# Residual add moved to an accumulating DMA, layer-norm statistics deferred by one step, and two side tiles per batch instead of one

A Trainium2 kernel in raw Bass, reviewed for correctness before it was run.

## The reference

~~~python
import numpy as np
import jax
import jax.numpy as jnp
def _softmax(x, axis=-1):
    return jax.nn.softmax(x, axis=axis)
def _gelu(x):
    return jax.nn.gelu(x, approximate=True)
def _silu(x):
    return jax.nn.silu(x)
def _sigmoid(x):
    return jax.nn.sigmoid(x)
def _layernorm(x, axis=-1, eps=1e-05):
    m = jnp.mean(x, axis=axis, keepdims=True)
    v = jnp.var(x, axis=axis, keepdims=True)
    return (x - m) / jnp.sqrt(v + eps)
def _scatter_add(tgt, idx, src, axis=0):
    return tgt.at[idx].add(src)
def _segment_sum(src, seg, n):
    return jax.ops.segment_sum(src, seg, n)
kernel_name = 'mk_adj_resnorm_d1_adj_r2_79a59b'
def setup_inputs(seed: int=0):
    np.random.seed(seed)
    _w = jnp.asarray
    def _rec_inputs():
        import jax
        import jax.numpy as jnp
        _gk = jax.random.key(seed)
        x = -0.0005963 + 1.001 * jax.random.normal(jax.random.fold_in(_gk, 1), (16, 512, 384), jnp.float32)
        _a = jax.random.bernoulli(jax.random.fold_in(_gk, 2), 0.03125, (16, 512, 512))
        _a = jnp.logical_or(_a, jnp.swapaxes(_a, -1, -2))
        _a = jnp.logical_or(_a, jnp.eye(512, dtype=bool))
        adj = _a
        return (x, adj)
    x, adj = _rec_inputs()
    def _L0_gnn_setup():
        import jax, jax.numpy as jnp
        import numpy as np
        ATT_HEAD = 12
        IN_DIM = 384
        OUT_DIM = IN_DIM // ATT_HEAD
        LEAKY_ALPHA = 0.2
        B, N = (8, 256)
        key = jax.random.key(seed)
        ks = jax.random.split(key, 8)
        feat_in = jax.random.normal(ks[0], (B, N, IN_DIM), dtype=jnp.float32)
        adj = jax.random.randint(ks[1], (B, N, N), 0, 2) > 0
        lim_W = float(np.sqrt(6.0 / (IN_DIM + OUT_DIM)))
        W = jax.random.uniform(ks[2], (ATT_HEAD, IN_DIM, OUT_DIM), minval=-lim_W, maxval=lim_W, dtype=jnp.float32)
        b = jnp.zeros((OUT_DIM,), dtype=jnp.float32)
        lim_w = float(np.sqrt(6.0 / (OUT_DIM + 1)))
        w_src = jax.random.uniform(ks[3], (ATT_HEAD, OUT_DIM, 1), minval=-lim_w, maxval=lim_w, dtype=jnp.float32)
        w_dst = jax.random.uniform(ks[4], (ATT_HEAD, OUT_DIM, 1), minval=-lim_w, maxval=lim_w, dtype=jnp.float32)
        std_H = float(np.sqrt(2.0 / (IN_DIM + IN_DIM)))
        H_w = jax.random.normal(ks[5], (IN_DIM, IN_DIM), dtype=jnp.float32) * std_H
        H_b = jax.random.normal(ks[6], (IN_DIM,), dtype=jnp.float32) * 0.01
        return {'feat_in': feat_in, 'adj': adj, 'W': W, 'b': b, 'w_src': w_src, 'w_dst': w_dst, 'H_w': H_w, 'H_b': H_b}
    _L0_gnn_all = _L0_gnn_setup()
    _L0_gnn_in = {k: v for k, v in _L0_gnn_all.items() if k in ('W', 'b', 'w_src', 'w_dst', 'H_w', 'H_b')}
    del _L0_gnn_all
    return {'x': x, 'adj': adj, 'L0_gnn_W': _L0_gnn_in['W'], 'L0_gnn_b': _L0_gnn_in['b'], 'L0_gnn_w_src': _L0_gnn_in['w_src'], 'L0_gnn_w_dst': _L0_gnn_in['w_dst'], 'L0_gnn_H_w': _L0_gnn_in['H_w'], 'L0_gnn_H_b': _L0_gnn_in['H_b']}
def reference(x, adj, L0_gnn_W, L0_gnn_b, L0_gnn_w_src, L0_gnn_w_dst, L0_gnn_H_w, L0_gnn_H_b):
    import jax
    import jax.numpy as jnp
    def _L0_gnn_ref(feat_in, adj, W, b, w_src, w_dst, H_w, H_b):
        import jax, jax.numpy as jnp
        import numpy as np
        ATT_HEAD = 12
        IN_DIM = 384
        OUT_DIM = IN_DIM // ATT_HEAD
        LEAKY_ALPHA = 0.2
        B, N = (8, 256)
        h = jnp.einsum('bnd,ade->bane', feat_in, W)
        th = jnp.tanh(h)
        attn_src = jnp.einsum('bane,aeo->bano', th, w_src)
        attn_dst = jnp.einsum('bane,aeo->bano', th, w_dst)
        attn = attn_src + jnp.swapaxes(attn_dst, 2, 3)
        attn = jnp.where(attn >= 0, attn, LEAKY_ALPHA * attn)
        mask = ~adj[:, None, :, :]
        attn = jnp.where(mask, jnp.float32(-999.0), attn)
        attn = jax.nn.softmax(attn, axis=-1)
        feat_out = jnp.einsum('banm,bame->bane', attn, h) + b
        feat_out = jnp.swapaxes(feat_out, 1, 2).reshape(feat_in.shape[0], feat_in.shape[1], -1)
        feat_out = jax.nn.elu(feat_out)
        gate = jax.nn.sigmoid(feat_in @ H_w.T + H_b)
        return gate * feat_out + (1.0 - gate) * feat_in
    x = _layernorm(x + _L0_gnn_ref(x, adj, L0_gnn_W, L0_gnn_b, L0_gnn_w_src, L0_gnn_w_dst, L0_gnn_H_w, L0_gnn_H_b), axis=-1)
    return x
_drawn_inputs = setup_inputs
def setup_inputs(seed=0):
    import zlib
    import numpy as np
    out = dict(_drawn_inputs(seed))
    spreads = {'L0_gnn_b': (0.0, 0.1)}
    factors = {'L0_gnn_H_b': 35.675}
    for name, (base, spread) in spreads.items():
        noise = np.random.default_rng([zlib.crc32(name.encode()), seed]).standard_normal(out[name].shape)
        drawn = base * np.exp(spread * noise) if base else spread * noise
        out[name] = jnp.asarray(drawn.astype(out[name].dtype))
    for name, factor in factors.items():
        out[name] = (out[name] * factor).astype(out[name].dtype)
    return out
~~~

## The kernel before

This version passed the check below.

Parts that the change does not touch are left out, as marked.

~~~python
import concourse.bass as bass
from concourse import mybir
from contextlib import ExitStack
F32 = mybir.dt.float32
F32R = mybir.dt.float32r
BF16 = mybir.dt.bfloat16
U8 = mybir.dt.uint8
U16 = mybir.dt.uint16
I32 = mybir.dt.int32
ALU = mybir.AluOpType
ACT = mybir.ActivationFunctionType
AX = mybir.AxisListType
P = 128
ALPHA = 0.2
EPS = 1e-5
TINY = 2.0 ** -90
LIFT = 2.0 ** 60
def gat_layernorm(nc, x, xT, adjT, W, HwT, w_rows, bias, H_b, out):
    B, N, D = x.shape
    E = bias.shape[1]
    H = D // E
    C = N // P
    KD = D // P
    HP = H // 2
    VW = 64
    SLOTS = 16
    SETUP = 12
    DVE_SETUP = 13
    WARM = 12
    VSLOTS = 3
    VB = 32
    SIDE = 1
    EW = 4 * H - SIDE
    assert N == 512 and H * E == D and B % 2 == 0
    ctx = ExitStack()
    with ctx:
        def sb(name, shape, dt=F32):
            return ctx.enter_context(nc.sbuf_tensor(name, shape, dt))
        def pb(name):
            return ctx.enter_context(nc.psum_tensor(name, [P, 512], F32))
        def sem(name):
            return ctx.enter_context(nc.semaphore(name))
        xT_in = sb("xT_in", [P, KD, N])
        xT_hi = sb("xT_hi", [P, 2, KD, N], F32R)
# ... lines 45 to 113 left out
        HG = [pb("hg0"), pb("hg1")]
        ADJ_WORDS = [ctx.enter_context(nc.psum_tensor(n, [P, 2, N // 2], I32)) for n in ("adj01", "adj23")]
        ADJ = [ADJ_WORDS[c // 2][:, c % 2].bitcast(U8).rearrange("p (n f) -> p n f", f=4)[:, :, 0:2] for c in range(C)]
        OUT = [pb("out_T0"), pb("out_T1")]
        TR = [pb("tr0"), pb("tr1")]
        G_BANK = [HG[0], HG[1], HG[1], HG[0]]
        G_BANK_LAST = [HG[0], HG[1], HG[0], HG[1]]
        d_max_T = HG[0][:, P:2 * P]
        d_max = HG[0][:, 2 * P:2 * P + H]
        mean_ps = HG[1][:, D:D + H // 4]
        mean_first_ps = TR[0][:, 0:H // 4]
        V_FIRST = [TR[0], HG[1]]
        names = """st_last ld_w ld_wg ld_cols ld_hb ld_xT ld_x ld_adj st_y st_v ld_v0 ld_v1 ld_v2 ld_b bias_first rows_first spread_first spread_copied
            pool_setup dve_setup adj_done gate_bias_split gate_bias_done
            w_hi_done w_lo_done xhi_done xlo_done h_done th_done thw_done thh_done sd_done hcopy_done g_done gate_done add_gate_bias tanh_done add_bias_done hb_sum_done hm_done
            scores mxT_done mxb_done exps_done v_turned vals_done
            ew_ready ew_free adj_side_done side_u side_scored side_ready outT_copied tr_done inv_done att_done
            out_bias_done x_forms_done gate1_done elu_exp_done elu_done mixed moments sums_done mean_done squares_done var_done rstd_done y_done ld_x_last rest_last_done exp_last_done elu_last_done y_early_done elu_late_done y_late_done stats_done last_y_done""".split()
        S = {n: sem(n) for n in names}
        ld_v = [S["ld_v0"], S["ld_v1"], S["ld_v2"]]
        NSC = 4
        NEX = 5
        EARLY = slice(0, 3 * VW)
        MIDDLE = slice(3 * VW, 5 * VW)
        FINAL = slice(5 * VW, D)
        def twos(tile):
            return tile.rearrange("p (n f) -> p n f", f=2)
# ... lines 141 to 147 left out
        v_rows = nc.dram_tensor("v_rows", [2, H, N], F32, kind="Internal").ap()
# ... lines 149 to 163 left out
        def _(sp):
# ... lines 165 to 189 left out
            def load_xT(b):
                sp.wait_ge(S["xhi_done"], C * b)
                sp.wait_ge(S["xlo_done"], C * b)
                sp.dma_start(xT_in[:], xT_v[b]).then_inc(S["ld_xT"], 16)
            def step(b, q, first, last, ahead=True):
# ... lines 195 to 199 left out
                    sp.dma_start(adj_in[:], adj_v[b + 1]).then_inc(S["ld_adj"], 16)
                if last:
                    sp.wait_ge(S["xhi_done"], C * B)
                    sp.wait_ge(S["xlo_done"], C * B)
                    sp.dma_start(x_last, x_v[b]).then_inc(S["ld_x_last"], 16)
                for j in range(VSLOTS, HP):
                    sp.wait_ge(S["ew_ready"], EW * b + 2 * C * (j - 2))
                    load_v(b, q, j)
                if last:
                    return
                if not first:
                    sp.wait_ge(S["x_forms_done"], b)
                    sp.wait_ge(S["mixed"], 3 * b + 3)
                sp.dma_start(x_in[:], x_v[b]).then_inc(S["ld_x"], 16)
                if not last:
                    store_v(b + 1, 1 - q)
                    sp.wait_ge(S["st_v"], 64 * b + 128)
                    for j in range(VSLOTS):
                        if j:
                            sp.wait_ge(S["ew_ready"], EW * b + min(2 * C * (j + 4), EW))
                        if j == VSLOTS - 1:
                            sp.wait_ge(S["side_scored"], 2 * SIDE * b + 2 * SIDE)
                        load_v(b + 1, 1 - q, j)
            def after():
                for c in range(2, C):
                    sp.wait_ge(S["last_y_done"], c - 1)
                    sp.dma_start(out_v[B - 1][:, c], y_last[:, c]).then_inc(S["st_last"], 16)
                sp.wait_ge(S["st_y"], 16 * B + 32)
                sp.wait_ge(S["st_last"], 32)
            program(sp, step, before, after)
        @block.gpsimd
        def _(pool):
            g = nc.gpsimd
            def before():
                g.sem_inc(S["mixed"], 3)
                g.memset(gate_bias_in, 0.0).then_inc(S["pool_setup"], 1)
                g.memset(ident[:], 0.0).then_inc(S["pool_setup"], 1)
                g.memset(mean_w[:], TINY / N).then_inc(S["pool_setup"], 1)
                g.memset(half[:], -0.5).then_inc(S["pool_setup"], 1)
                g.memset(minus1[:], -1.0).then_inc(S["pool_setup"], 1)
                g.memset(plus1[:], 1.0).then_inc(S["pool_setup"], 1)
                g.memset(quarter[:], 0.25).then_inc(S["pool_setup"], 1)
                g.memset(share[:], 1.0 / D).then_inc(S["pool_setup"], 1)
                g.memset(minus_share[:], -1.0 / D).then_inc(S["pool_setup"], 1)
                g.memset(eps[:], EPS / 4).then_inc(S["pool_setup"], 1)
                pool.wait_ge(S["pool_setup"], 10)
                g.affine_select(out=ident[:], in_=ident[:], compare_op=ALU.not_equal, fill=1.0, base=0,
# ... lines 247 to 251 left out
                for c in range(C):
                    split_low(1, 1, c)
            def weigh(b, c):
                pool.wait_ge(S["th_done"], C * b + c + 1)
                pool.wait_ge(S["sd_done"], C * b + c - 1)
                g.tensor_tensor(th_w[:, c % 2], th[:, c].unsqueeze(1).broadcast_to([P, 2, D]), score_w[:],
                                ALU.mult).then_inc(S["thw_done"], 1)
                pool.wait_ge(S["thw_done"], C * b + c + 1)
                if c == C - 1:
                    pool.wait_ge(S["hcopy_done"], C * b + C)
                t = th_w[:, c % 2].rearrange("p s (h e) -> p (s h) e", e=E)
                g.tensor_tensor(t[:, :, 0:E // 2], t[:, :, 0:E // 2], t[:, :, E // 2:E], ALU.add).then_inc(S["thh_done"], 1)
            def split_low(b, q, c):
                n = slice(c * P, (c + 1) * P)
                pool.wait_ge(S["xhi_done"], C * b + c + 1)
                g.tensor_tensor(xT_lo[:, q, :, n], xT_in[:, :, n], xT_hi[:, q, :, n].bitcast(F32),
                                ALU.subtract).then_inc(S["xlo_done"], 1)
            def add_bias(b):
                pool.dma_start(h_sb[:].rearrange("p c d -> p (c d)"), bias_rows, accum_op=ALU.add).then_inc(S["add_bias_done"], 16)
            def add_gate_bias(b):
                pool.dma_start(gate_tanh[:].rearrange("p c d -> p (c d)"), gate_bias_rows,
                               accum_op=ALU.add).then_inc(S["add_gate_bias"], 16)
            def add_rows(b, q):
                pool.wait_ge(S["add_bias_done"], 16 * b)
                g.tensor_tensor(hb_sum[:], h_sb[:, 0:2], h_sb[:, 2:4], ALU.add).then_inc(S["hb_sum_done"], 1)
                pool.wait_ge(S["hb_sum_done"], 2 * b - 1)
                if not isinstance(b, int) or b > 1:
                    pool.wait_ge(S["hm_done"], b - 1)
                g.tensor_tensor(hb_tot[:, q], hb_sum[:, 0], hb_sum[:, 1], ALU.add).then_inc(S["hb_sum_done"], 1)
            def values(b, q):
                if not isinstance(b, int) or b:
                    pool.wait_ge(S["add_bias_done"], 16 * b)
                pool.wait_ge(S["exps_done"], NEX * b + 5)
                for c in range(C):
# ... lines 286 to 288 left out
                    g.tensor_tensor(o[:, :, 0:E], h_sb[:, c].rearrange("p (h e) -> p h e", e=E),
                                    o[:, :, E:E + 1].broadcast_to([P, H, E]), ALU.mult).then_inc(S["vals_done"], 1)
            def side_tiles(b):
                pool.wait_ge(S["adj_side_done"], b + 1)
                pool.wait_ge(S["side_scored"], 2 * SIDE * b + 2 * SIDE)
                tiles = ew[:, SLOTS - SIDE:SLOTS, :]
                g.tensor_tensor(tiles, tiles, adj_side[:].unsqueeze(1).broadcast_to([P, SIDE, N]), ALU.mult).then_inc(S["side_ready"], 1)
            def subtract_x(b):
                pool.wait_ge(S["elu_done"], b + 1)
                pool.wait_ge(S["x_forms_done"], b + 1)
                g.tensor_tensor(ex[:], ex[:], x_plus1[:], ALU.subtract).then_inc(S["mixed"], 1)
            def mix(b):
                pool.wait_ge(S["gate1_done"], b + 1)
                pool.wait_ge(S["mixed"], 3 * b + 4)
                g.tensor_tensor(ex[:], gate[:], ex[:], ALU.mult).then_inc(S["mixed"], 1)
                pool.wait_ge(S["mixed"], 3 * b + 5)
                pool.wait_ge(S["st_y"], 16 * b + 16)
                g.tensor_tensor(y[:], x_in[:], ex[:], ALU.add).then_inc(S["mixed"], 1)
            def mean(b):
                pool.wait_ge(S["sums_done"], C * b + C)
                g.tensor_tensor(neg_mean[:], sums[:], minus_share[:], ALU.mult).then_inc(S["mean_done"], 1)
            def variance(b):
                pool.wait_ge(S["squares_done"], C * b + C)
                g.tensor_tensor(var[:], squares[:], share[:], ALU.mult).then_inc(S["var_done"], 1)
                pool.wait_ge(S["var_done"], 2 * b + 1)
                g.tensor_tensor(var[:], var[:], eps[:], ALU.add).then_inc(S["var_done"], 1)
                pool.wait_ge(S["var_done"], 2 * b + 2)
            def scale(b):
                g.tensor_tensor(rstd[:], var[:], half[:], ALU.pow).then_inc(S["rstd_done"], 1)
                pool.wait_ge(S["rstd_done"], 2 * b + 1)
                g.tensor_tensor(shift[:], neg_mean[:], rstd[:], ALU.mult).then_inc(S["rstd_done"], 1)
            def step_last(b, q):
                subtract_x(b - 1)
                mix(b - 1)
                pool.wait_ge(S["gate1_done"], B)
                pool.wait_ge(S["x_forms_done"], B)
                g.tensor_tensor(rest_last[:], gate[:], x_plus1[:], ALU.mult).then_inc(S["rest_last_done"], 1)
                mean(b - 1)
                pool.wait_ge(S["rest_last_done"], 1)
                g.tensor_tensor(rest_last[:], x_last, rest_last[:], ALU.subtract).then_inc(S["rest_last_done"], 1)
                side_tiles(b)
                y = y_last[:, :, EARLY]
                pool.wait_ge(S["exp_last_done"], 3)
                g.tensor_tensor(y, y, above_last[:, :, EARLY], ALU.add).then_inc(S["elu_last_done"], 1)
                pool.wait_ge(S["elu_last_done"], 1)
                g.tensor_tensor(y, y, gate[:, :, EARLY], ALU.mult).then_inc(S["y_early_done"], 1)
                pool.wait_ge(S["rest_last_done"], 2)
                pool.wait_ge(S["y_early_done"], 1)
                g.tensor_tensor(y, y, rest_last[:, :, EARLY], ALU.add).then_inc(S["y_early_done"], 1)
                variance(b - 1)
                scale(b - 1)
            def step(b, q, first, last, ahead=True):
                if last:
                    step_last(b, q)
                    return
                if not last:
                    for c in range(C):
                        weigh(b + 1, c)
                if not last:
                    add_bias(b + 1)
                if first:
                    pool.wait_ge(S["gate_bias_split"], 2)
                    g.tensor_tensor(gate_bias[:], gate_bias_in, gate_bias_off, ALU.subtract).then_inc(S["gate_bias_done"], 1)
                if not first:
                    subtract_x(b - 1)
                    mix(b - 1)
                if not last:
                    add_rows(b + 1, 1 - q)
                    values(b + 1, 1 - q)
                side_tiles(b)
                if not first:
                    mean(b - 1)
                if ahead:
                    for c in range(C):
                        if c == 0:
                            pool.wait_ge(S["gate_done"], C * b + C)
                        split_low(b + 2, q, c)
                else:
                    pool.wait_ge(S["gate_done"], C * b + C)
                add_gate_bias(b)
                if not first:
                    variance(b - 1)
                    scale(b - 1)
            def after():
                pool.wait_ge(S["moments"], C + 1)
                g.tensor_tensor(rstd[:], var[:], half[:], ALU.pow).then_inc(S["rstd_done"], 1)
                pool.wait_ge(S["moments"], C + 2)
                pool.wait_ge(S["rstd_done"], 2 * B - 1)
                g.tensor_tensor(shift[:], neg_mean[:], rstd[:], ALU.mult).then_inc(S["rstd_done"], 1)
            program(pool, step, before, after)
        @block.scalar
        def _(act):
            a = nc.scalar
            def before():
                act.wait_ge(S["ld_w"], 16)
                a.activation(w_hi[:, :, 0:D], w_in, ACT.Copy).then_inc(S["w_hi_done"], 1)
                for c in range(C):
                    split(0, 0, c)
# ... lines 387 to 402 left out
                act.wait_ge(S["gate_bias_split"], 1)
                a.activation(gate_bias_off, gate_bias_hi, ACT.Copy, scale=low_row[:, 0:1]).then_inc(S["gate_bias_split"], 1)
            def w_gate_high():
                act.wait_ge(S["ld_wg"], 16)
                a.activation(w_hi[:, :, D:2 * D], w_gate_in, ACT.Copy).then_inc(S["w_hi_done"], 1)
            def split(b, q, c):
                n = slice(c * P, (c + 1) * P)
                act.wait_ge(S["ld_xT"], 16 * b + 16)
                if not isinstance(b, int) or b > 1:
                    act.wait_ge(S["g_done"], C * (b - 2) + c + 1)
                a.activation(xT_hi[:, q, :, n], xT_in[:, :, n], ACT.Copy).then_inc(S["xhi_done"], 1)
            def features(b, c):
                act.wait_ge(S["h_done"], C * b + c + 1)
                if not isinstance(b, int) or b > 1:
                    act.wait_ge(S["vals_done"], C * b)
                if not isinstance(b, int) or b:
                    act.wait_ge(S["thw_done"], C * (b - 1) + c + 1)
                a.activation(th[:, c], feature_bank(b, c)[:, 0:D], ACT.Tanh).then_inc(S["th_done"], 1)
                if isinstance(b, int) and b == 1:
                    act.wait_ge(S["vals_done"], c + 1)
                    act.wait_ge(S["rows_first"], 2)
                a.activation(h_sb[:, c], feature_bank(b, c)[:, 0:D], ACT.Identity, bias=plus1[:, 0:1]).then_inc(S["hcopy_done"], 1)
            def gates(b, c):
                act.wait_ge(S["g_done"], C * b + c + 1)
                act.wait_ge(S["gate1_done"], b)
                a.activation(gate_tanh[:, c], G_BANK[c][:, 0:D], ACT.Copy).then_inc(S["gate_done"], 1)
            def gates_last(b, c):
                act.wait_ge(S["g_done"], C * b + c + 1)
                act.wait_ge(S["gate1_done"], b)
                a.activation(gate_tanh[:, c], G_BANK_LAST[c][:, 0:D], ACT.Tanh, scale=0.5).then_inc(S["gate_done"], 1)
            def exps(b, q):
                act.wait_ge(S["scores"], NSC * b + 3)
                a.activation(s_pos[:], s_rel[:], ACT.Relu).then_inc(S["exps_done"], 1)
                act.wait_ge(S["exps_done"], NEX * b + 1)
                act.wait_ge(S["v_turned"], b)
                a.activation(v[:, :, 0:H], s_pos[:], ACT.Exp, scale=ALPHA - 1).then_inc(S["exps_done"], 1)
                act.wait_ge(S["scores"], NSC * b + 4)
                a.activation(u[:, q], d_rel[:], ACT.Exp, scale=1 - ALPHA).then_inc(S["exps_done"], 1)
                act.wait_ge(S["exps_done"], NEX * b + 2)
                a.activation(s_pos[:], d_rel[:], ACT.Exp, scale=ALPHA).then_inc(S["exps_done"], 1)
                act.wait_ge(S["exps_done"], NEX * b + 4)
                a.activation(vals[:, q, :, :, E], s_pos[:], ACT.Copy, scale=LIFT).then_inc(S["exps_done"], 1)
            def side_tiles(b, q):
                act.wait_ge(S["side_ready"], b)
                for i in range(SIDE):
                    h = H - SIDE + i
                    a.activation(minus_u[:, i:i + 1], u[:, q, C - 1, h:h + 1], ACT.Copy, scale=-1.0).then_inc(S["side_u"], 1)
                act.wait_ge(ld_v[2], 32 * b + 32)
                act.wait_ge(S["ew_free"], 4 * H * b + 4 * H)
                act.wait_ge(S["side_u"], SIDE * b + SIDE)
                for i in range(SIDE):
                    k = 2 - SIDE + i
                    a.activation(ew[:, SLOTS - SIDE + i, :], v_all[:, 2, k], ACT.Relu, bias=minus_u[:, i:i + 1]).then_inc(S["side_scored"], 1)
                for i in range(SIDE):
                    h = H - SIDE + i
                    act.wait_ge(S["side_scored"], 2 * SIDE * b + i + 1)
                    a.activation(ew[:, SLOTS - SIDE + i, :], ew[:, SLOTS - SIDE + i, :], ACT.Identity,
                                 bias=u[:, q, C - 1, h:h + 1]).then_inc(S["side_scored"], 1)
            def adjacency(b, c):
                act.wait_ge(S["ld_adj"], 16 * b + 16)
                if not isinstance(b, int) or b:
                    act.wait_ge(S["ew_ready"], EW * b + (0 if c // 2 else SIDE - C))
                a.activation(ADJ_WORDS[c // 2][:, c % 2], adj_in[:, c].bitcast(U16), ACT.Copy).then_inc(S["adj_done"], 1)
            def adjacency_side(b):
# ... lines 467 to 469 left out
            def out_biases(b, q):
                act.wait_ge(S["hm_done"], b + 1)
                if not isinstance(b, int) or b > 1:
                    act.wait_ge(S["outT_copied"], HP * (b - 1))
                m = out_bias[:, q].rearrange("p (i s) -> p i s", s=2)
                for r in range(4):
                    rows = slice(VW * (r % 2), VW * (r % 2) + E)
                    means = mean_first_ps if isinstance(b, int) and b == 0 else mean_ps
                    a.activation(m[rows, :, r // 2], means[E * r:E * r + E, :], ACT.Copy).then_inc(S["out_bias_done"], 1)
            def copy_out(b, q, j):
                act.wait_ge(S["ew_free"], SLOTS + 4 * H * b + 8 * j + 8)
                if j > 1 or not isinstance(b, int) or b:
                    act.wait_ge(S["tr_done"], HP * b + j - 1)
                if j == 0:
                    act.wait_ge(S["out_bias_done"], 4 * b + 4)
                a.activation(att_T[:, j % 2], OUT[j % 2][:], ACT.Identity, bias=out_bias[:, q, j:j + 1]).then_inc(S["outT_copied"], 1)
            def x_forms(b):
                act.wait_ge(S["ld_x"], 16 * b + 16)
                act.wait_ge(S["mixed"], 3 * b + 3)
                a.activation(x_plus1[:], x_in[:], ACT.Identity, bias=plus1[:, 0:1]).then_inc(S["x_forms_done"], 1)
            def gate_quarter(b):
                if isinstance(b, int) and b == B - 1:
                    act.wait_ge(S["gate_done"], C * b + C)
                else:
                    gate_tanh_pass(b)
                gate_quarter_pass(b)
            def gate_tanh_pass(b):
                act.wait_ge(S["add_gate_bias"], 16 * b + 16)
                a.activation(gate_tanh[:], gate_tanh[:], ACT.Tanh, scale=0.5).then_inc(S["tanh_done"], 1)
            def gate_quarter_pass(b):
                if not isinstance(b, int) or b < B - 1:
                    act.wait_ge(S["tanh_done"], b + 1)
                act.wait_ge(S["mixed"], 3 * b + 2)
                a.activation(gate[:], gate_tanh[:], ACT.Identity, bias=quarter[:, 0:1], scale=0.25).then_inc(S["gate1_done"], 1)
            def elu_exp(b, q):
                act.wait_ge(S["att_done"], HP * b + HP)
                a.activation(ex[:], att[:, q], ACT.Exp, bias=minus1[:, 0:1]).then_inc(S["elu_exp_done"], 1)
            def row_sums(b):
                act.wait_ge(S["mixed"], 3 * b + 6)
                if not isinstance(b, int) or b:
                    act.wait_ge(S["squares_done"], C * b)
                for c in range(C):
                    if c > 1:
                        act.wait_ge(S["sums_done"], C * b + c - 1)
                    a.activation(scratch[:, c % 2], y[:, c], ACT.Copy, accum_out=sums[:, c:c + 1]).then_inc(S["sums_done"], 1)
            def row_squares(b, lo=0, hi=C):
                act.wait_ge(S["mean_done"], b + 1)
                for c in range(lo, hi):
                    if c > 1:
                        act.wait_ge(S["squares_done"], C * b + c - 1)
                    a.activation(scratch[:, c % 2], y[:, c], ACT.Square, bias=neg_mean[:, c:c + 1],
                                 accum_out=squares[:, c:c + 1]).then_inc(S["squares_done"], 1)
            def normalise(b, lo=0, hi=C):
                act.wait_ge(S["rstd_done"], 2 * b + 2)
                for c in range(lo, hi):
                    a.activation(y[:, c], y[:, c], ACT.Identity, bias=shift[:, c:c + 1],
                                 scale=rstd[:, c:c + 1]).then_inc(S["y_done"], 1)
                if hi < C:
                    return
                act.wait_ge(S["y_done"], C * b + C)
                act.dma_start(out_v[b], y[:]).then_inc(S["st_y"], 16)
            def step(b, q, first, last, ahead=True):
                if last:
                    step_last(b, q)
                    return
                if first:
                    step_first(b, q)
                    return
                features(b + 1, 0)
                if not isinstance(b, int) or b > 1:
                    normalise(b - 2, 0, 2)
                features(b + 1, 1)
                elu_exp(b - 1, 1 - q)
                features(b + 1, 2)
                features(b + 1, 3)
                if not isinstance(b, int) or b > 1:
                    normalise(b - 2, 2, C)
                x_forms(b - 1)
                gate_tanh_pass(b - 1)
                copy_out(b, q, 0)
                copy_out(b, q, 1)
                gate_quarter_pass(b - 1)
                gates(b, 0)
                gates(b, 1)
                copy_out(b, q, 2)
                exps(b + 1, 1 - q)
                copy_out(b, q, 3)
                gates(b, 2)
                side_tiles(b, q)
                row_sums(b - 1)
                gates(b, 3)
                if ahead:
                    for c in range(C):
                        split(b + 2, q, c)
                out_biases(b + 1, 1 - q)
                row_squares(b - 1, 0, 2)
                for c in range(2):
                    adjacency(b + 1, c)
                copy_out(b, q, 4)
                row_squares(b - 1, 2, C)
                adjacency_side(b + 1)
                for c in range(2, C):
                    adjacency(b + 1, c)
                copy_out(b, q, 5)
            def step_first(b, q):
                features(b + 1, 0)
                out_biases(0, 0)
                copy_out(b, q, 0)
                for c in range(1, C):
                    features(b + 1, c)
                copy_out(b, q, 1)
                gates(b, 0)
# ... lines 582 to 610 left out
                gate_quarter(b)
                copy_out(b, q, 2)
                row_sums(b - 1)
                copy_out(b, q, 3)
                side_tiles(b, q)
                exp_early(q)
                copy_out(b, q, 4)
                row_squares(b - 1)
                exp_late(q, 0, MIDDLE)
                copy_out(b, q, 5)
            def x_last_form():
                act.wait_ge(S["ld_x_last"], 16)
                act.wait_ge(S["mixed"], 3 * (B - 1) + 1)
                a.activation(x_plus1[:], x_last, ACT.Identity, bias=plus1[:, 0:1]).then_inc(S["x_forms_done"], 1)
            def exp_early(q):
                y = y_last[:, :, EARLY]
                act.wait_ge(S["att_done"], HP * (B - 1) + 3)
                act.wait_ge(S["mixed"], 3 * (B - 1) + 3)
                a.activation(y, att[:, q, :, EARLY], ACT.Relu, bias=plus1[:, 0:1], scale=-1.0).then_inc(S["exp_last_done"], 1)
                act.wait_ge(S["gate1_done"], B)
                a.activation(above_last[:, :, EARLY], att[:, q, :, EARLY], ACT.Relu,
                             bias=minus1[:, 0:1]).then_inc(S["exp_last_done"], 1)
                act.wait_ge(S["exp_last_done"], 2)
                a.activation(y, y, ACT.Exp, scale=-1.0).then_inc(S["exp_last_done"], 1)
            def exp_late(q, i, cols):
                act.wait_ge(S["att_done"], HP * B - 1 + i)
                a.activation(y_last[:, :, cols], att[:, q, :, cols], ACT.Exp, bias=minus1[:, 0:1]).then_inc(S["exp_last_done"], 1)
            def after():
                q = (B - 1) % 2
                exp_late(q, 1, FINAL)
                normalise(B - 2)
                act.wait_ge(S["rstd_done"], 2 * B)
                for c in range(2):
                    a.activation(y_last[:, c], y_last[:, c], ACT.Identity, bias=shift[:, c:c + 1],
                                 scale=rstd[:, c:c + 1]).then_inc(S["y_done"], 1)
                for c in range(2):
                    act.wait_ge(S["y_done"], C * (B - 1) + c + 1)
# ... lines 648 to 650 left out
        def _(dve):
            ve = nc.vector
            def before():
# ... lines 654 to 667 left out
                dve.wait_ge(S["ld_w"], 16)
                dve.wait_ge(S["w_hi_done"], 1)
                ve.tensor_tensor(w_lo[:, :, 0:D], w_in, w_hi[:, :, 0:D].bitcast(F32),
                                 ALU.subtract).then_inc(S["w_lo_done"], 1)
                for c in range(C):
                    n = slice(c * P, (c + 1) * P)
                    dve.wait_ge(S["xhi_done"], c + 1)
                    ve.tensor_tensor(xT_lo[:, 0, :, n], xT_in[:, :, n], xT_hi[:, 0, :, n].bitcast(F32),
                                     ALU.subtract).then_inc(S["xlo_done"], 1)
                dve.wait_ge(S["dve_setup"], DVE_SETUP)
                dve.wait_ge(S["w_lo_done"], 1)
                dve.wait_ge(S["ld_cols"], 16)
                for c in range(C):
# ... lines 681 to 686 left out
                dve.wait_ge(S["ld_b"], 16)
                dve.wait_ge(S["hcopy_done"], C)
                for c in range(C):
                    o = h_sb[:, c].rearrange("p (h e) -> p h e", e=E)
                    ve.tensor_tensor(o, o, bias_row[:].unsqueeze(1).broadcast_to([P, H, E]), ALU.add).then_inc(S["bias_first"], 1)
                turn_v(0)
            def turn_v(b):
# ... lines 694 to 696 left out
            def rows_first():
                dve.wait_ge(S["bias_first"], C)
                ve.tensor_tensor(hb_sum[:], h_sb[:, 0:2], h_sb[:, 2:4], ALU.add).then_inc(S["rows_first"], 1)
                dve.wait_ge(S["rows_first"], 1)
                ve.tensor_tensor(hb_tot[:, 0], hb_sum[:, 0], hb_sum[:, 1], ALU.add).then_inc(S["rows_first"], 1)
            def sc(b, k):
                dve.wait_ge(S["scores"], NSC * b + k)
            def head_products(b, c):
                dve.wait_ge(S["th_done"], C * b + c + 1)
                if b:
                    dve.wait_ge(S["sd_done"], C * b + c - 1)
                ve.tensor_tensor(th_w[:, c % 2], th[:, c].unsqueeze(1).broadcast_to([P, 2, D]), score_w[:],
                                 ALU.mult).then_inc(S["thw_done"], 1)
            def gate_low():
                dve.wait_ge(S["w_hi_done"], 2)
                ve.tensor_tensor(w_lo[:, :, D:2 * D], w_gate_in, w_hi[:, :, D:2 * D].bitcast(F32),
                                 ALU.subtract).then_inc(S["w_lo_done"], 1)
            def head_sums(b, c):
                if isinstance(b, int) and b == 0:
                    dve.wait_ge(S["thw_done"], C * b + c + 1)
                    t = th_w[:, c % 2].rearrange("p s (h e) -> p (s h) e", e=E)
                else:
                    dve.wait_ge(S["thh_done"], C * (b - 1) + c + 1)
                    t = th_w[:, c % 2].rearrange("p s (h e) -> p (s h) e", e=E)[:, :, 0:E // 2]
                ve.tensor_reduce(sd_ckh[:, 2 * H * c:2 * H * (c + 1)], t, AX.X, ALU.add).then_inc(S["sd_done"], 1)
            def scores_max(b):
                dve.wait_ge(S["sd_done"], C * b + C)
                ve.tensor_reduce(d_max_c[:, 0:H], sd[:, 1].rearrange("p c h -> p h c"), AX.X, ALU.max).then_inc(S["scores"], 1)
            def scores_all_max(b):
                dve.wait_ge(S["mxT_done"], b + 1)
                ve.tensor_reduce(d_max_r[0:H, :], d_max_T[0:H, :], AX.X, ALU.max).then_inc(S["scores"], 1)
            def scores_rel(b):
                m = d_max.unsqueeze(1).broadcast_to([P, C, H])
                def relative():
                    dve.wait_ge(S["mxb_done"], b + 1)
                    ve.tensor_tensor(s_rel[:], sd[:, 0], m, ALU.add).then_inc(S["scores"], 1)
                    ve.tensor_tensor(d_rel[:], sd[:, 1], m, ALU.subtract).then_inc(S["scores"], 1)
                return [relative]
            def edges(b, q, j, between):
                for i in range(2 * C + 1):
# ... lines 737 to 752 left out
                    ve.scalar_tensor_tensor(out=twos(ew[:, (2 * C * j + i) % SLOTS, :]), in0=twos(v_all[:, j % VSLOTS, k]), scalar=u[:, q, c, h:h + 1],
                                            in1=ADJ[c], op0=ALU.max, op1=ALU.mult).then_inc(S["ew_ready"], 1)
            def attended(b, q, j):
                t = TR[j % 2][:].rearrange("p (c k w) -> p c k w", c=C, k=2)
# ... lines 757 to 759 left out
                def quotients():
                    dve.wait_ge(S["inv_done"], HP * b + j + 1)
                    o = att[:, q].rearrange("p c (h e) -> p c h e", e=E)[:, :, 2 * j:2 * j + 2, :]
                    ve.tensor_tensor(o, t[:, :, :, 0:E], rden[:, j % 2].unsqueeze(3).broadcast_to([P, C, 2, E]),
                                     ALU.mult).then_inc(S["att_done"], 1)
                return [inverses, quotients]
            def elu(b, q):
                dve.wait_ge(S["elu_exp_done"], b + 1)
                ve.scalar_tensor_tensor(out=ex[:], in0=ex[:], scalar=1.0, in1=att[:, q], op0=ALU.min,
                                        op1=ALU.max).then_inc(S["elu_done"], 1)
            def step(b, q, first, last, ahead=True):
                dve.wait_ge(S["exps_done"], NEX * b + NEX)
                for j in range(HP):
# ... lines 773 to 1065 left out
def kernel(x, adj, L0_gnn_W, L0_gnn_b, L0_gnn_w_src, L0_gnn_w_dst, L0_gnn_H_w, L0_gnn_H_b):
# ... lines 1067 to 1070 left out
    H, D, E = W.shape
    arrays = {
# ... lines 1073 to 1078 left out
        "bias": np.tile(np.asarray(L0_gnn_b), (x.shape[1] // 128 * H, 1)),
        "H_b": np.tile(np.asarray(L0_gnn_H_b), (x.shape[1] // 128 + 1, 1)),
# ... lines 1081 to 1083 left out
    args = [nc.dram_tensor(k, a.shape, mybir.dt.from_np(a.dtype), kind="ExternalInput").ap() for k, a in arrays.items()]
    out = nc.dram_tensor("out", x.shape, mybir.dt.from_np(x.dtype), kind="ExternalOutput").ap()
# ... lines 1086 to 1089 left out
~~~

## The change

The change takes load off the busy engines in the software-pipelined GAT and layer-norm loop. The Pool add of `x_in` into `y` becomes an accumulating DMA straight from DRAM, so `x_in` is free once `x_forms` has read it and `mixed` counts two per batch instead of three. The variance and reciprocal root of a batch move into the next step, after the first `weigh`, so Pool no longer waits on the row squares at the end of a step. A second edge tile per batch moves from the Vector engine to the scalar and Pool side path through `SIDE = 2`.

~~~diff
--- before.py
+++ after.py
@@ -28,9 +28,9 @@
     DVE_SETUP = 13
     WARM = 12
     VSLOTS = 3
     VB = 32
-    SIDE = 1
+    SIDE = 2
     EW = 4 * H - SIDE
     assert N == 512 and H * E == D and B % 2 == 0
     ctx = ExitStack()
     with ctx:
@@ -124,9 +124,9 @@
         mean_first_ps = TR[0][:, 0:H // 4]
         V_FIRST = [TR[0], HG[1]]
         names = """st_last ld_w ld_wg ld_cols ld_hb ld_xT ld_x ld_adj st_y st_v ld_v0 ld_v1 ld_v2 ld_b bias_first rows_first spread_first spread_copied
             pool_setup dve_setup adj_done gate_bias_split gate_bias_done
-            w_hi_done w_lo_done xhi_done xlo_done h_done th_done thw_done thh_done sd_done hcopy_done g_done gate_done add_gate_bias tanh_done add_bias_done hb_sum_done hm_done
+            w_hi_done w_lo_done xhi_done xlo_done h_done th_done thw_done thh_done sd_done hcopy_done g_done gate_done add_gate_bias tanh_done add_bias_done add_x_done hb_sum_done hm_done
             scores mxT_done mxb_done exps_done v_turned vals_done
             ew_ready ew_free adj_side_done side_u side_scored side_ready outT_copied tr_done inv_done att_done
             out_bias_done x_forms_done gate1_done elu_exp_done elu_done mixed moments sums_done mean_done squares_done var_done rstd_done y_done ld_x_last rest_last_done exp_last_done elu_last_done y_early_done elu_late_done y_late_done stats_done last_y_done""".split()
         S = {n: sem(n) for n in names}
@@ -208,9 +208,8 @@
                 if last:
                     return
                 if not first:
                     sp.wait_ge(S["x_forms_done"], b)
-                    sp.wait_ge(S["mixed"], 3 * b + 3)
                 sp.dma_start(x_in[:], x_v[b]).then_inc(S["ld_x"], 16)
                 if not last:
                     store_v(b + 1, 1 - q)
                     sp.wait_ge(S["st_v"], 64 * b + 128)
@@ -230,9 +229,9 @@
         @block.gpsimd
         def _(pool):
             g = nc.gpsimd
             def before():
-                g.sem_inc(S["mixed"], 3)
+                g.sem_inc(S["mixed"], 2)
                 g.memset(gate_bias_in, 0.0).then_inc(S["pool_setup"], 1)
                 g.memset(ident[:], 0.0).then_inc(S["pool_setup"], 1)
                 g.memset(mean_w[:], TINY / N).then_inc(S["pool_setup"], 1)
                 g.memset(half[:], -0.5).then_inc(S["pool_setup"], 1)
@@ -298,13 +297,13 @@
                 pool.wait_ge(S["x_forms_done"], b + 1)
                 g.tensor_tensor(ex[:], ex[:], x_plus1[:], ALU.subtract).then_inc(S["mixed"], 1)
             def mix(b):
                 pool.wait_ge(S["gate1_done"], b + 1)
-                pool.wait_ge(S["mixed"], 3 * b + 4)
-                g.tensor_tensor(ex[:], gate[:], ex[:], ALU.mult).then_inc(S["mixed"], 1)
-                pool.wait_ge(S["mixed"], 3 * b + 5)
+                pool.wait_ge(S["mixed"], 2 * b + 3)
                 pool.wait_ge(S["st_y"], 16 * b + 16)
-                g.tensor_tensor(y[:], x_in[:], ex[:], ALU.add).then_inc(S["mixed"], 1)
+                g.tensor_tensor(y[:], gate[:], ex[:], ALU.mult).then_inc(S["mixed"], 1)
+                pool.wait_ge(S["mixed"], 2 * b + 4)
+                pool.dma_start(y[:], x_v[b], accum_op=ALU.add).then_inc(S["add_x_done"], 16)
             def mean(b):
                 pool.wait_ge(S["sums_done"], C * b + C)
                 g.tensor_tensor(neg_mean[:], sums[:], minus_share[:], ALU.mult).then_inc(S["mean_done"], 1)
             def variance(b):
@@ -319,8 +318,10 @@
                 g.tensor_tensor(shift[:], neg_mean[:], rstd[:], ALU.mult).then_inc(S["rstd_done"], 1)
             def step_last(b, q):
                 subtract_x(b - 1)
                 mix(b - 1)
+                variance(b - 2)
+                scale(b - 2)
                 pool.wait_ge(S["gate1_done"], B)
                 pool.wait_ge(S["x_forms_done"], B)
                 g.tensor_tensor(rest_last[:], gate[:], x_plus1[:], ALU.mult).then_inc(S["rest_last_done"], 1)
                 mean(b - 1)
@@ -341,9 +342,13 @@
                 if last:
                     step_last(b, q)
                     return
                 if not last:
-                    for c in range(C):
+                    weigh(b + 1, 0)
+                    if not isinstance(b, int) or b > 1:
+                        variance(b - 2)
+                        scale(b - 2)
+                    for c in range(1, C):
                         weigh(b + 1, c)
                 if not last:
                     add_bias(b + 1)
                 if first:
@@ -355,21 +360,18 @@
                 if not last:
                     add_rows(b + 1, 1 - q)
                     values(b + 1, 1 - q)
                 side_tiles(b)
-                if not first:
-                    mean(b - 1)
                 if ahead:
                     for c in range(C):
                         if c == 0:
                             pool.wait_ge(S["gate_done"], C * b + C)
                         split_low(b + 2, q, c)
                 else:
                     pool.wait_ge(S["gate_done"], C * b + C)
+                if not first:
+                    mean(b - 1)
                 add_gate_bias(b)
-                if not first:
-                    variance(b - 1)
-                    scale(b - 1)
             def after():
                 pool.wait_ge(S["moments"], C + 1)
                 g.tensor_tensor(rstd[:], var[:], half[:], ALU.pow).then_inc(S["rstd_done"], 1)
                 pool.wait_ge(S["moments"], C + 2)
@@ -484,9 +486,9 @@
                     act.wait_ge(S["out_bias_done"], 4 * b + 4)
                 a.activation(att_T[:, j % 2], OUT[j % 2][:], ACT.Identity, bias=out_bias[:, q, j:j + 1]).then_inc(S["outT_copied"], 1)
             def x_forms(b):
                 act.wait_ge(S["ld_x"], 16 * b + 16)
-                act.wait_ge(S["mixed"], 3 * b + 3)
+                act.wait_ge(S["mixed"], 2 * b + 1)
                 a.activation(x_plus1[:], x_in[:], ACT.Identity, bias=plus1[:, 0:1]).then_inc(S["x_forms_done"], 1)
             def gate_quarter(b):
                 if isinstance(b, int) and b == B - 1:
                     act.wait_ge(S["gate_done"], C * b + C)
@@ -498,15 +500,15 @@
                 a.activation(gate_tanh[:], gate_tanh[:], ACT.Tanh, scale=0.5).then_inc(S["tanh_done"], 1)
             def gate_quarter_pass(b):
                 if not isinstance(b, int) or b < B - 1:
                     act.wait_ge(S["tanh_done"], b + 1)
-                act.wait_ge(S["mixed"], 3 * b + 2)
+                act.wait_ge(S["mixed"], 2 * b + 2)
                 a.activation(gate[:], gate_tanh[:], ACT.Identity, bias=quarter[:, 0:1], scale=0.25).then_inc(S["gate1_done"], 1)
             def elu_exp(b, q):
                 act.wait_ge(S["att_done"], HP * b + HP)
                 a.activation(ex[:], att[:, q], ACT.Exp, bias=minus1[:, 0:1]).then_inc(S["elu_exp_done"], 1)
             def row_sums(b):
-                act.wait_ge(S["mixed"], 3 * b + 6)
+                act.wait_ge(S["add_x_done"], 16 * b + 16)
                 if not isinstance(b, int) or b:
                     act.wait_ge(S["squares_done"], C * b)
                 for c in range(C):
                     if c > 1:
@@ -535,16 +537,14 @@
                 if first:
                     step_first(b, q)
                     return
                 features(b + 1, 0)
-                if not isinstance(b, int) or b > 1:
-                    normalise(b - 2, 0, 2)
                 features(b + 1, 1)
                 elu_exp(b - 1, 1 - q)
                 features(b + 1, 2)
                 features(b + 1, 3)
                 if not isinstance(b, int) or b > 1:
-                    normalise(b - 2, 2, C)
+                    normalise(b - 2)
                 x_forms(b - 1)
                 gate_tanh_pass(b - 1)
                 copy_out(b, q, 0)
                 copy_out(b, q, 1)
@@ -555,19 +555,18 @@
                 exps(b + 1, 1 - q)
                 copy_out(b, q, 3)
                 gates(b, 2)
                 side_tiles(b, q)
-                row_sums(b - 1)
                 gates(b, 3)
                 if ahead:
                     for c in range(C):
                         split(b + 2, q, c)
                 out_biases(b + 1, 1 - q)
-                row_squares(b - 1, 0, 2)
+                row_sums(b - 1)
+                copy_out(b, q, 4)
                 for c in range(2):
                     adjacency(b + 1, c)
-                copy_out(b, q, 4)
-                row_squares(b - 1, 2, C)
+                row_squares(b - 1)
                 adjacency_side(b + 1)
                 for c in range(2, C):
                     adjacency(b + 1, c)
                 copy_out(b, q, 5)
@@ -619,14 +618,14 @@
                 exp_late(q, 0, MIDDLE)
                 copy_out(b, q, 5)
             def x_last_form():
                 act.wait_ge(S["ld_x_last"], 16)
-                act.wait_ge(S["mixed"], 3 * (B - 1) + 1)
+                act.wait_ge(S["mixed"], 2 * (B - 1) + 1)
                 a.activation(x_plus1[:], x_last, ACT.Identity, bias=plus1[:, 0:1]).then_inc(S["x_forms_done"], 1)
             def exp_early(q):
                 y = y_last[:, :, EARLY]
                 act.wait_ge(S["att_done"], HP * (B - 1) + 3)
-                act.wait_ge(S["mixed"], 3 * (B - 1) + 3)
+                act.wait_ge(S["mixed"], 2 * (B - 1) + 2)
                 a.activation(y, att[:, q, :, EARLY], ACT.Relu, bias=plus1[:, 0:1], scale=-1.0).then_inc(S["exp_last_done"], 1)
                 act.wait_ge(S["gate1_done"], B)
                 a.activation(above_last[:, :, EARLY], att[:, q, :, EARLY], ACT.Relu,
                              bias=minus1[:, 0:1]).then_inc(S["exp_last_done"], 1)
~~~

## The check

The check is the build for the chip, then a run in the instruction-level simulator with its race detector on. The run must end, and the outputs must be finite and agree with the reference within bounds. The ways it can end:

A. it passes
B. a data race: two accesses to the same memory (SBUF, PSUM or DRAM) that nothing orders, a PSUM bank conflict among them
C. a semaphore race: a wait that different increments can meet, or an increment or clear that is not ordered with a wait and can change what the wait sees
D. deadlock or hang: instructions wait on each other for ever, whether the build finds the cycle, the simulator stops, or the run times out
E. NaN or inf turns up in an output or on the way
F. wrong values: finite, but they differ from the reference by more than the check allows
G. a read of memory that was never written or still holds another tile's data, or an access out of bounds
H. the build refuses the kernel: no space, an operand or instruction that the hardware rules do not allow, or a check of the builder such as low-precision accumulation
I. the chip stops the program with an error

## The review, before the run

**Renumbering of `mixed`.** The initial count is 2, `subtract_x(b)` brings it to 2b+3 and the product in `mix(b)` to 2b+4.
- `x_forms(b)` waits for 2b+1, which is `subtract_x(b-1)`, the last reader of `x_plus1`.
- `gate_quarter_pass(b)` waits for 2b+2, the previous product, the last reader of `gate`.
- `x_last_form` waits for 2B-1 and `exp_early` for 2B; both match batch B-2. Safe.

**`x_in`.** Only `x_forms` reads it now, so dropping the `mixed` wait on SP and keeping `x_forms_done` is enough.

**`ex`.** `elu_exp(b-1)` overwrites it. The scalar engine has already passed `row_sums(b-2)`, which waits on `add_x_done`. That DMA is issued only after Pool saw the product finish. Safe.

**`add_x_done`.** There is one DMA per batch, and `row_sums(b)` waits for 16b+16. The next DMA needs `gate1_done` from a scalar pass later than that wait, so two never overlap on the semaphore. The DMA skill page allows accumulation only from GpSimd, which is where it is issued. Shapes match the existing `x_in` load.

**`SIDE = 2`.** The side tiles are heads 10 and 11, chunk 3, in slots 14 and 15.
- `ew_free` at 4H*b+4H, with 16 initial credits, means tiles 0 to 31 are consumed, which frees both slots.
- The `SIDE - C` term in `adjacency` implies that edges go chunk by chunk with the two heads inside, so the last two edges are these tiles.
- `side_scored` rises by 4 per batch, as the waits expect. The hidden edge and matmul code is not verified.

**Statistics buffers.** `squares` and `neg_mean` now live across a step boundary. `normalise(b-2)` sees `rstd_done` before `row_sums(b-1)`, which gates `mean(b-1)`. `row_squares(b-1)` follows it on the same engine and gates `variance(b-1)`. No overwrite is early.

**`y` and `st_y`.** The single `y` is normalised in place and stored, and the next product must wait for that store. `mix(b)` waits with `pool.wait_ge(S["st_y"], 16 * b + 16)`. `mix(0)` needs 16 before any store, and the final SP wait is 16B+32 against 16(B-1)+32 from stores (taking the two hidden last-batch stores to count here). So the initial credit is 16, and `mix(b)` needs stores 0 to b-1.

In an ordinary step Pool runs `weigh(b+1, 0)`, `variance(b-2)`, `scale(b-2)`, and only later `mix(b-1)`. The scale lets `normalise(b-2)` run, its store raises `st_y`, and `mix(b-1)` proceeds. That order works.

**Least trusted place: Pool's `step_last`.** The order there is `subtract_x(b - 1)`, `mix(b - 1)`, `variance(b - 2)`, `scale(b - 2)`. With B = 16 and b = 15:
- `mix(14)` waits for `st_y` of 16*14+16 = 240. Initial credit plus stores 0 to 12 give 224, so it needs the store of batch 13.
- That store is at the end of `normalise(13)`, which waits for `rstd_done` of 2*13+2 = 28.
- Ordinary step 14 ran `scale(12)`, leaving `rstd_done` at 26. The only call of `scale(13)` is in `step_last`, behind the blocked `mix(14)`.

Pool waits for the store, the store waits for `normalise(13)`, and that waits for a Pool instruction behind Pool's own wait. Ordinary steps end at `normalise(12)` and `after` does `normalise(14)`, so `normalise(13)` must sit in the scalar engine's hidden last step. Its position does not matter, because its `rstd_done` wait cannot be met. If `x_forms(14)` stands behind it, Pool stops even earlier, in `subtract_x(14)`.

The old version ran `scale(b - 1)` at the end of step 14, so batch 13 was ready before `step_last`. The deferral moved it to the wrong side of `mix`. No other increment of `rstd_done` or `st_y` in the code shown breaks the cycle.

Chances: A 3%, B 3%, C 1%, D 89%, E 0%, F 1%, G 1%, H 2%, I 0%.
Forecast: D

## The result

The version deadlocked.

~~~text
DeadlockException: Deadlock detected!
simulate(): machine quiescent with 33 timeline(s) still parked — deadlock:
  core 0 I-1714: parked on SemWait { wait: SyncWait { sync_type: semaphore, id: 168, ant_name: Some("rstd_done"), wait_mode: sem_ge_imm, wait_value: Some(28), wait_reg: None }, receive_overhead_ns: 8 }
  core 0 I-1715: parked on DeviceAcquire { device: Engine { engine: Activation, component: WAIT_STAGE }, role: OTHER, parts: DeviceParts { mask: 65535, mode: 0 } }
  core 0 I-1716: parked on DeviceAcquire { device: Engine { engine: Activation, component: WAIT_STAGE }, role: OTHER, parts: DeviceParts { mask: 65535, mode: 0 } }
  core 0 I-1717: parked on DeviceAcquire { device: Engine { engine: Activation, component: WAIT_STAGE }, role: OTHER, parts: DeviceParts { mask: 65535, mode: 0 } }
  core 0 I-1719: parked on DeviceAcquire { device: Engine { engine: Activation, component: WAIT_STAGE }, role: OTHER, parts: DeviceParts { mask: 65535, mode: 0 } }
  core 0 I-284: parked on SemWait { wait: SyncWait { sync_type: semaphore, id: 147, ant_name: Some("ew_ready"), wait_mode: sem_ge_imm, wait_value: Some(714), wait_reg: None }, receive_overhead_ns: 0 }
  core 0 I-2952: parked on SemWait { wait: SyncWait { sync_type: semaphore, id: 154, ant_name: Some("tr_done"), wait_mode: sem_ge_imm, wait_value: Some(92), wait_reg: None }, receive_overhead_ns: 7 }
  core 0 I-2954: parked on DeviceAcquire { device: Engine { engine: DVE, component: WAIT_STAGE }, role: OTHER, parts: DeviceParts { mask: 65535, mode: 0 } }
  core 0 I-2956: parked on DeviceAcquire { device: Engine { engine: DVE, component: WAIT_STAGE }, role: OTHER, parts: DeviceParts { mask: 65535, mode: 0 } }
  core 0 I-2958: parked on DeviceAcquire { device: Engine { engine: DVE, component: WAIT_STAGE }, role: OTHER, parts: DeviceParts { mask: 65535, mode: 0 } }
  core 0 I-4727: parked on DeviceAcquire { device: Engine { engine: PE, component: WAIT_STAGE }, role: OTHER, parts: DeviceParts { mask: 65535, mode: 0 } }
  core 0 I-4727: parked on SemWait { wait: SyncWait { sync_type: semaphore, id: 134, ant_name: Some("gate_done"), wait_mode: sem_ge_imm, wait_value: Some(62), wait_reg: None }, receive_overhead_ns: 29 }
  core 0 I-4728: parked on DeviceAcquire { device: Engine { engine: PE, component: WAIT_STAGE }, role: OTHER, parts: DeviceParts { mask: 65535, mode: 0 } }
  core 0 I-4729: parked on DeviceAcquire { device: Engine { engine: PE, component: WAIT_STAGE }, role: OTHER, parts: DeviceParts { mask: 65535, mode: 0 } }
[cut]
~~~

## The repair

A later version passed the same check. Against the failing version:

~~~diff
--- before.py
+++ after.py
@@ -311,22 +311,22 @@
                 g.tensor_tensor(var[:], squares[:], share[:], ALU.mult).then_inc(S["var_done"], 1)
                 pool.wait_ge(S["var_done"], 2 * b + 1)
                 g.tensor_tensor(var[:], var[:], eps[:], ALU.add).then_inc(S["var_done"], 1)
                 pool.wait_ge(S["var_done"], 2 * b + 2)
             def scale(b):
                 g.tensor_tensor(rstd[:], var[:], half[:], ALU.pow).then_inc(S["rstd_done"], 1)
                 pool.wait_ge(S["rstd_done"], 2 * b + 1)
                 g.tensor_tensor(shift[:], neg_mean[:], rstd[:], ALU.mult).then_inc(S["rstd_done"], 1)
             def step_last(b, q):
+                variance(b - 2)
+                scale(b - 2)
                 subtract_x(b - 1)
                 mix(b - 1)
-                variance(b - 2)
-                scale(b - 2)
                 pool.wait_ge(S["gate1_done"], B)
                 pool.wait_ge(S["x_forms_done"], B)
                 g.tensor_tensor(rest_last[:], gate[:], x_plus1[:], ALU.mult).then_inc(S["rest_last_done"], 1)
                 mean(b - 1)
                 pool.wait_ge(S["rest_last_done"], 1)
                 g.tensor_tensor(rest_last[:], x_last, rest_last[:], ALU.subtract).then_inc(S["rest_last_done"], 1)
                 side_tiles(b)
                 y = y_last[:, :, EARLY]
                 pool.wait_ge(S["exp_last_done"], 3)
~~~

## Why

The fault is the order of four calls in Pool's `step_last`:

`subtract_x(b - 1)`
`mix(b - 1)`
`variance(b - 2)`
`scale(b - 2)`

The change deferred the statistics of a batch by one step. Ordinary step b now runs `scale(b - 2)` after `weigh(b + 1, 0)`, well before `mix(b - 1)`. In `step_last` the deferred pair was placed after `mix`.

With B = 16, `step_last` has b = 15. Code order on each engine:
- Pool: `mix(14)` stands first, and inside it `pool.wait_ge(S["st_y"], 16 * b + 16)`, here 240. `scale(13)` stands after it.
- Activation: `act.wait_ge(S["rstd_done"], 2 * b + 2)` of `normalise(13)` stands first, here 28. The store `act.dma_start(out_v[b], y[:]).then_inc(S["st_y"], 16)` stands after it.

Each `scale` adds two to `rstd_done`. Ordinary step 14 ran `scale(12)`, so 13 batches are done and the count is 26. In Pool's order the next to raise it, to 28, is `scale(13)`. With an initial credit of 16, inferred because `mix(0)` needs 16 before any store, stores 0 to 12 bring `st_y` to 224. The value 240 needs the store of batch 13. So Pool waits for Activation's store, and Activation waits for a Pool instruction behind Pool's own wait.

The tool message confirms the Activation side: I-1714 is parked on `rstd_done` with value 28, and the next four instructions listed wait for the Activation engine. Other entries fit as victims:
- `ew_ready` 714 is 46*15 + 8*3, the value of the SP wait before `load_v` for j = 5 in the last step.
- `gate_done` 62 is 4*15 + 2, parked on PE. In the code shown only Activation's `gates` and `gates_last` raise `gate_done`.
- `tr_done` 92 is 6*15 + 2, also a last-step value.

The repair moves `variance(b - 2)` and `scale(b - 2)` to the head of `step_last`. Their inputs are ready without the blocked work. `variance(13)` needs `squares_done` of 4*13 + 4 = 56 from `row_squares(13)`, which Activation issues in step 14. `mean(13)` also ran on Pool in step 14. Then `rstd_done` reaches 28, `normalise(13)` stores `y`, `st_y` reaches 240 and `mix(14)` proceeds. This is a cure and not a silenced check: every wait keeps its value, and only the producer moves ahead of the wait that depends on it. The version with it passed.

The rest of the change is not the cause. `SIDE = 2`, the new `mixed` numbering, the accumulating DMA with `add_x_done`, and the dropped `mixed` wait on SP are untouched by the repair hunk, and the repaired version passed with them.

The printed part of the message is cut before any entry that shows Pool's wait. Activation's last step is among the lines left out. If `x_forms(14)` stands behind `normalise(13)` there, Pool stops earlier, at `pool.wait_ge(S["x_forms_done"], b + 1)` in `subtract_x(14)`. The repair covers both cases, because it places the pair ahead of both calls. Placing it between `subtract_x` and `mix` would be enough only in the other case (not run).

## On a chip

Yes: the chip would hang too, because each engine waits on a semaphore that only a later instruction of the other can lead to raising, whatever the timing. This rests on the order of the code, and on the Trainium skill's "Debugging Trainium Hangs" page, which lists unsatisfiable semaphore waits as a usual cause of kernel hangs and describes the timeout that ends such an execute.

## The review in hindsight

The review named the fault and the letter. The deciding step was to check the deferred pair separately in the ordinary step and in `step_last`, then compute the counts: `st_y` 240 against 224, and `rstd_done` 28 against 26. The tool printed the same 28 for a parked wait on `rstd_done`.

It inferred that `normalise(13)` must sit in the hidden last step from the fact that ordinary steps end at `normalise(12)` and `after` runs `normalise(14)`. The parked instruction bears this out. It also left open whether Pool stops in `mix(14)` or in `subtract_x(14)`, which the cut message still does not settle. No real flaw shows.

## What to carry to other kernels

When a change delays a stage by one step in a software pipeline, recheck every separately written step (first, ordinary, last, after) for the order of the moved call against each wait that depends on it. A correct order in the ordinary step says nothing about the last one. For each in-place buffer, write out the chain from the statistic through the normalise pass and the store to the next overwrite. Then confirm with real counts that no engine waits on the end of that chain before it has issued its own link.
